# A change to a kernel

A Trainium2 kernel in raw Bass. Each change is traced through the code before it is run; then its result is given, and at the end why.

## The inputs

From the reference program:

~~~python
kernel_name = 'mk_prb_d1_jaxref_r4_40b166'
_drawn_inputs = setup_inputs
def setup_inputs(seed: int=0):
    np.random.seed(seed)
    _w = jnp.asarray
    def _L0_attn_setup():
        import jax, jax.numpy as jnp
        import numpy as np
        import math
        FACTOR = 1
        key = jax.random.key(seed)
        x = jax.random.normal(key, (8, 128, 1024), dtype=jnp.float32)
        return {'x': x}
    _L0_attn_in = _L0_attn_setup()
    def _L0_ffn_setup():
        import jax, jax.numpy as jnp
        import numpy as np
        _TRIPLES = [(1, 2, 3), (1, 4, 5), (1, 7, 6), (2, 4, 6), (2, 5, 7), (3, 4, 7), (3, 6, 5)]
        def _oct_struct():
            S = np.zeros((8, 8, 8), np.float32)
            S[0, 0, 0] = 1.0
            for i in range(1, 8):
                S[0, i, i] = 1.0
                S[i, 0, i] = 1.0
                S[i, i, 0] = -1.0
            for a, b, c in _TRIPLES:
                for x, y, z in ((a, b, c), (b, c, a), (c, a, b)):
                    S[x, y, z] = 1.0
                    S[y, x, z] = -1.0
            return jnp.asarray(S)
        S_OCT = _oct_struct()
        N_EMBD = 1024
        HIDDEN = 2732
        def ternary_dequant(W):
            scale = jnp.mean(jnp.abs(W))
            Wq = scale * jnp.clip(jnp.round(W / scale), -1.0, 1.0)
            return W + jax.lax.stop_gradient(Wq - W)
        def oct_ternary_linear(xp, W):
            Wq = ternary_dequant(W)
            M = jnp.einsum('jik,jod->koid', S_OCT, Wq)
            return jnp.einsum('...id,koid->...ko', xp, M)
        key = jax.random.key(seed)
        k1, k2, k3, k4 = jax.random.split(key, 4)
        B, T = (2, 512)
        d8, h8 = (N_EMBD // 8, HIDDEN // 8)
        std_in = 1.0 / np.sqrt(N_EMBD)
        std_h = 1.0 / np.sqrt(HIDDEN)
        return {'x': jax.random.normal(k1, (B, T, N_EMBD), jnp.float32), 'w_gate': jax.random.normal(k2, (8, h8, d8), jnp.float32) * std_in, 'w_up': jax.random.normal(k3, (8, h8, d8), jnp.float32) * std_in, 'w_down': jax.random.normal(k4, (8, d8, h8), jnp.float32) * std_h}
    _L0_ffn_in = _L0_ffn_setup()
    _d = {'L0_attn_x': _L0_attn_in['x'], 'L0_ffn_w_gate': _L0_ffn_in['w_gate'], 'L0_ffn_w_up': _L0_ffn_in['w_up'], 'L0_ffn_w_down': _L0_ffn_in['w_down']}
    _x0 = _d['L0_attn_x']
    _d['L0_attn_x'] = jax.random.normal(jax.random.fold_in(jax.random.key(seed), 1), (1, 2048, 1024), dtype=_x0.dtype)
    del _x0
    return _d
def setup_inputs(seed=0):
    import zlib
    import numpy as np
    out = dict(_drawn_inputs(seed))
    spreads = {}
    factors = {}
    for name, (base, spread) in spreads.items():
        noise = np.random.default_rng([zlib.crc32(name.encode()), seed]).standard_normal(out[name].shape)
        drawn = base * np.exp(spread * noise) if base else spread * noise
        out[name] = jnp.asarray(drawn.astype(out[name].dtype))
    for name, factor in factors.items():
        out[name] = (out[name] * factor).astype(out[name].dtype)
    return out
~~~

## The kernel

This version passes the check below. Parts that the changes do not touch are left out, as marked.

~~~python
def octonion_ffn_attention_kernel(nc, x, w_gate, w_up, w_down, dft, lag, out):
    import concourse.bass as bass
    from concourse import mybir
    from contextlib import ExitStack
    F32, F16, I32 = mybir.dt.float32, mybir.dt.float16, mybir.dt.int32
    ALU, ACT, AX = mybir.AluOpType, mybir.ActivationFunctionType, mybir.AxisListType
    P = 128
    ROWS, D = x.shape
    NJ, HB, DB = w_gate.shape
    NC = 3
    CH = -(-HB // NC)
    WIDE = tuple(len(range(c, HB, NC)) for c in range(NC))
    T = 256
    NT = T // P
    G = ROWS // T
# ... lines 16 to 18 left out
    XS = 512.0
    HS = 2.0 ** -7
# ... lines 21 to 23 left out
    NL = lag.shape[2]
    NQ = dft.shape[1]
# ... lines 26 to 32 left out
                     ((0, 0, 15), (0, 11, 8), (1, 1, 9), (1, 10, 14), (2, 4, 13), (2, 15, 10), (3, 5, 11), (3, 14, 12)))
    DOWN_TERMS = (((0, 20, 2), (0, 23, 7), (1, 16, 1), (1, 17, 5), (2, 18, 3), (2, 21, 4), (3, 19, 6), (3, 22, 0)),
                  ((0, 21, 2), (0, 24, 4), (1, 19, 0), (1, 20, 7), (2, 22, 5), (2, 23, 1), (3, 18, 6), (3, 25, 3)))
# ... lines 36 to 45 stand in the diff
            units += [("G", g, c, 0)]
            if c == 1 or c == 2 and g < G - 1:
                units += [("N", g - 1, c - 1)]
            units += [("U", g, c, 0)]
            if c and g < G - 1:
                units += [("X", g + 1, c - 1)]
            units += [("G", g, c, 1), ("U", g, c, 1)]
            if c == 2 and g < G - 1:
                units += [("F", g + 1)]
# ... lines 55 to 64 stand in the diff
    halves, free_after = {}, {(G - 1, NC - 1): [("U", G - 2, NC - 1, 1)]}
    spare = [(i, None) for i in range(8)]
    for u in units:
# ... lines 68 to 74 left out
    sum_at, var_at, rstd_at, norm_at, dot_at = {}, {}, {}, {}, {}
    for g in range(2, G):
        a, b = g - 2, g - 1
        sum_at[place["F", b]], sum_at[place["G", b, 0, 0]] = (g, 0), (g, 1)
# ... lines 79 to 94 stand in the diff
    for _, g, t in n_no:
        z_at[place["N", g, t] + (t if g == G - 1 else 1 if t == 0 else 2 if g == G - 2 else 3)] = (g, t)
    bound_at = place["N", G - 1, 1]
    ctx = ExitStack()
    with ctx:
        def sb(name, shape, dt):
            return ctx.enter_context(nc.sbuf_tensor(name, shape, dt))
        def sem(name):
# ... lines 103 to 109 stand in the diff
        hs = sb("hs", [CH, 8, T], F32)
        pk = sb("pk", [P, 2, 2, T], F32)
        bd = sb("bd", [P, 2, 2, T], F32)
# ... lines 113 to 117 left out
        pw = sb("pw", [P, NQ, T], F16)
        dft_sb = sb("dft_sb", [P, NQ, NQ * P], F16)
        lag_sb = sb("lag_sb", [P, NQ, NL], F16)
        ident = sb("ident", [P, P], F32)
        ones = sb("ones", [P, P], F32)
        few = sb("few", [P, 24], F32)
# ... lines 124 to 129 stand in the diff
        r0 = sb("r0", [P, NT], F32)
        rr = sb("rr", [P, NT], F32)
        rs = sb("rs", [P, NTILE], F32)
# ... lines 133 to 140 left out
        stage = [raw[:, 7168:7168 + NJ * NC * DB], raw[:, 10240:10240 + NJ * NC * DB], raw[:, 13312:13312 + NJ * HB]]
        up_stage = [stage[m].rearrange("p (j c d) -> p j c d", j=NJ, c=NC) for m in range(2)]
        down_stage = stage[2].rearrange("p (j h) -> p j h", j=NJ)
# ... lines 144 to 150 stand in the diff
        slow_corr = slow[:, 2 * D:3 * D]
        slow_w = slow[:, 3 * D:4 * D]
# ... lines 153 to 159 left out
        acc = ctx.enter_context(nc.psum_tensor("acc", [P, 4, 2, 512], F32))
        def bank_pair(n, rows=P):
            return acc[0:rows, n % 4, :, :]
        x_in = [sem(f"x_in{t}") for t in range(NT)]; zx_in = [sem(f"zx_in{t}") for t in range(NT)]
        w_in = [sem(f"w_in{m}") for m in range(3)]; tab_in = sem("tab_in"); out_st = sem("out_st")
        const_done = sem("const_done"); pchain = sem("pchain"); zeroed = sem("zeroed"); row_zero = sem("row_zero"); padded = sem("padded"); table_in = sem("table_in")
        abs_done = [sem(f"abs_done{m}") for m in range(3)]
        total_mm = sem("total_mm"); total_read = sem("total_read"); thr_done = [sem(f"thr_done{m}") for m in range(3)]
        wt_mm = sem("wt_mm"); sign_done = sem("sign_done"); tern_done = sem("tern_done"); pairs_done = sem("pairs_done")
# ... lines 169 to 175 stand in the diff
        newton = sem("newton"); ln_done = sem("ln_done"); norm_done = sem("norm_done"); dot_done = sem("dot_done")
        power_done = sem("power_done"); bound_done = sem("bound_done"); z_done = sem("z_done"); tail_mult = sem("tail_mult"); tail_high = sem("tail_high"); tail_odd = sem("tail_odd"); tail_pair = sem("tail_pair"); tail_sum = sem("tail_sum"); tail_ready = sem("tail_ready"); out_done = sem("out_done")
        chain = sem("chain"); flag_sum = sem("flag_sum"); flag_done = sem("flag_done"); dve_tick = sem("dve_tick")
        s_sem = {n: sem("slow_" + n) for n in ("x_in", "ex_in", "dve", "act", "st", "ob")}
        s_lag = sem("slow_lag"); s_add = sem("slow_add")
# ... lines 181 to 183 left out
        def operand(g, c, t, form, level):
            rows = slice(0, WIDE[c])
# ... lines 186 to 200 left out
        def _(sp):
# ... lines 202 to 213 left out
            def load_x(g):
                sp.wait_ge(x_mm, x_no["X", g - 1, 1] + 1)
                sp.wait_ge(dot_done, NT * g)
                for t in range(NT):
                    sp.dma_start(xr[:, t, :], x_rows[NT * g + t, :, :]).then_inc(x_in[t], 16)
# ... lines 219 to 225 stand in the diff
                for t in range(NT):
                    k = NT * g + t
                    sp.wait_ge(out_done, k + 1)
                    sp.dma_start(out_rows[k, :, :], zx[:, t, :]).then_inc(out_st, 16)
# ... lines 230 to 237 left out
        def _(pe):
# ... lines 239 to 257 left out
            def gate_up(n, u, which):
                kind, g, c, Y = u
                wm = wg if kind == "G" else wu
                first = True
                if which == 0:
                    seen = set()
                    for i, (s, slot, form) in enumerate(UP_SPECTRAL[Y]):
                        for level in range(2):
                            last = nc.tensor.matmul(acc[:, n % 4, s // 2, T * (s % 2):T * (s % 2 + 1)], wm[:, c, slot, :],
                                                    xop[:, g % 2, form, level, :], start=s // 2 not in seen, stop=i % 4 == 3 and level == 1)
                            seen.add(s // 2)
                    last.then_inc(spec_mm, 1)
                else:
                    for i, (s, slot, form) in enumerate(UP_TERMS[Y]):
                        for level in range(2):
# ... lines 273 to 278 stand in the diff
                seen = set()
                for c in chunks:
                    if which == 0:
                        pe.wait_ge(h_ready, min(u_no["U", g, c, 1] + 1, LAST))
                        if u_no["U", g, c, 1] == LAST:
                            pe.wait_ge(tail_ready, t + 1)
                    for Y in range(2):
                        for i, (s, slot, form) in enumerate(table[Y]):
                            for level in range(2):
                                at = T * (s % 2) + P * Y
                                last = nc.tensor.matmul(acc[:, n % 4, s // 2, at:at + P], operand(g, c, t, form, level),
# ... lines 290 to 294 left out
            for n in range(N + 2):
                if n < N:
                    u = units[n]
                    kind = u[0]
                    owners = [units[i] for i in range(n - 4, -1, -4) if units[i][0] != "-"]
# ... lines 300 to 317 stand in the diff
                            down(n, u, 0, (0, 1))
                            pe.wait_ge(tail_ready, NT)
                            down(n + 1, units[n + 1], 0, (0,))
# ... lines 321 to 323 left out
                    elif kind == "X":
                        pe.wait_ge(norm_done, NT * u[1] + NT)
                        for i in range(4):
                            for t in range(NT):
                                j = 2 * i + u[2]
                                last = nc.tensor.transpose(acc[:, n % 4, i // 2, T * (i % 2) + P * t:T * (i % 2) + P * (t + 1)],
# ... lines 330 to 342 left out
                    elif kind == "T":
                        _, m, c = u
                        if c == 0:
                            pe.wait_ge(w_in[m], 64 if m < 2 else 16)
                        for j in range(NJ):
                            if m < 2:
                                src, rows, cols = up_stage[m][0:WIDE[c], j, c, :], P, WIDE[c]
                            else:
                                src, rows, cols = down_stage[:, j, c:c + NC * (WIDE[c] - 1) + 1:NC], WIDE[c], DB
                            last = nc.tensor.transpose(acc[0:rows, n % 4, j // 4, P * (j % 4):P * (j % 4) + cols], src,
                                                       ident[0:src.shape[0], 0:src.shape[0]])
                        last.then_inc(wt_mm, 1)
# ... lines 355 to 378 stand in the diff
                if lo == 96:
                    act.wait_ge(row_zero, 1)
                act.dma_start(stage[0][lo:hi, :].rearrange("p (j e) -> p j e", j=NJ),
                              w_gate[:, NC * lo:NC * hi, :].rearrange("j (p c) d -> p j (c d)", c=NC)).then_inc(w_in[0], 16)
# ... lines 383 to 387 left out
            def row_sum(g, t):
                k = NT * g + t
                act.wait_ge(x_in[t], 16 * (g + 1))
                if k:
                    act.wait_ge(sum_done, k)
                if g:
                    act.wait_ge(var_done, NT * g)
                nc.scalar.activation(junk[:, :], xr[:, t, :], ACT.Copy, accum_out=sm[:, k:k + 1]).then_inc(sum_done, 1)
                if t == NT - 1:
                    act.wait_ge(sum_done, k + 1)
                    nc.scalar.activation(nm[:, NT * g:NT * g + NT], sm[:, NT * g:NT * g + NT], ACT.Copy, scale=-1.0 / D).then_inc(mean_done, 1)
            def row_var(g, t):
                k = NT * g + t
                act.wait_ge(mean_done, g + 1)
                act.wait_ge(sum_done, NT * g + NT)
                if k:
                    act.wait_ge(var_done, k)
                nc.scalar.activation(junk[:, :], xr[:, t, :], ACT.Square, bias=nm[:, k:k + 1], accum_out=vr[:, k:k + 1]).then_inc(var_done, 1)
# ... lines 406 to 409 left out
            def absolute(m):
# ... lines 411 to 418 left out
                else:
                    act.wait_ge(abs_done[1], 1)
                    nc.scalar.activation(abs_junk[:, 0:NJ * HB], stage[2], ACT.Abs, accum_out=asum[:, 2, 0:1]).then_inc(abs_done[2], 1)
            def signs(n, u):
                _, m, c = u
                k = t_no[u]
                rows, cols = (P, WIDE[c]) if m < 2 else (WIDE[c], DB)
# ... lines 426 to 433 stand in the diff
                                         ACT.Sign, bias=thr[0:rows, m:m + 1]).then_inc(sign_done, 1)
            def eights(u):
# ... lines 436 to 450 stand in the diff
                    normalise(norm_at[n], 1)
                if n in z_at:
# ... lines 453 to 456 left out
                if n in round_at:
                    u = round_at[n]
                    _, g, c, Y = u
# ... lines 460 to 466 left out
                    nc.scalar.activation(half_of(g, c, NJ + 4 * Y, 0), by_tile(sums), ACT.Copy).then_inc(hhs_done if m < LAST else tail_high, 1)
                if 3 <= n < N + 3 and units[n - 3][0] == "U":
                    u = units[n - 3]
# ... lines 470 to 475 stand in the diff
                        act.wait_ge(tail_pair, 2)
                        h = last_h
                    for v in free_after[g, c]:
                        act.wait_ge(term_mm, prod_no[v] + 1)
                    nc.scalar.activation(half_of(g, c, 4 * Y, 0), by_tile(h), ACT.Copy).then_inc(hhi_done, 1)
# ... lines 481 to 484 left out
                if n < N:
                    u = units[n]
                    kind = u[0]
                    if u == ("T", 0, 0):
                        row_sum(0, 0)
                        row_sum(0, 1)
                        row_var(0, 0)
# ... lines 492 to 498 stand in the diff
                        pair = bank_pair(n)
                        if kind == "X":
                            act.wait_ge(x_mm, x_no[u] + 1)
                            nc.scalar.activation(pk[:, q % 2, :, :], pair[:, :, T:2 * T], ACT.Copy, scale=XS).then_inc(copied, 1)
# ... lines 503 to 509 stand in the diff
                        act.wait_ge(dft_mm, f_no[u] + 1)
# ... lines 511 to 548 stand in the diff
            act.wait_ge(flag_done, 1)
            rows_left = act.value_load(flag[0:1, 0:1])
# ... lines 551 to 563 left out
        def _(dve):
            count = [0]
            def link(ins):
                count[0] += 1
                ins.then_inc(chain, 1)
                dve.wait_ge(chain, count[0])
# ... lines 570 to 574 left out
            def thresholds(n, m):
                dve.wait_ge(total_mm, m + 1)
                nc.vector.tensor_reduce(tot[:, m:m + 1], acc[:, n % 4, 0, 0:2], AX.X, ALU.add).then_inc(total_read, 1)
                dve.wait_ge(total_read, m + 1)
                nc.vector.tensor_scalar_mul(thr[:, m:m + 1], tot[:, m:m + 1], 0.5 / N_W).then_inc(thr_done[m], 1)
                dve.wait_ge(thr_done[m], 1)
# ... lines 581 to 606 stand in the diff
                nc.vector.tensor_tensor(s[:, 0:3:2, :, :], two[:, :, 0, :, :], two[:, :, 1, :, :], ALU.add)
                nc.vector.tensor_tensor(s[:, 1:4:2, :, :], two[:, :, 0, :, :], two[:, :, 1, :, :], ALU.subtract).then_inc(pairs_done, 1)
                dve.wait_ge(pairs_done, k + 1)
                for op, (a, alu) in enumerate(((0, ALU.add), (0, ALU.subtract), (1, ALU.add), (1, ALU.subtract))):
                    if m < 2:
                        dst = (wg, wu)[m][:, c, 4 * op:4 * op + 4, 0:cols].rearrange("p (b v) d -> p b v d", b=2)
                    else:
                        dst = wd[0:rows, 4 * op:4 * op + 4, c, :].rearrange("p (b v) d -> p b v d", b=2)
                    last = nc.vector.tensor_tensor(dst, s[:, a:a + 1, :, :].broadcast_to([rows, 2, 2, cols]), s[:, 2:4, :, :], alu)
                last.then_inc(slots_done, 1)
            def dot(g, t):
                k = NT * g + t
                dve.wait_ge(norm_done, NT * g + NT)
                if k:
                    dve.wait_ge(dot_done, k)
                nc.vector.scalar_tensor_tensor(dj[:, :], xr[:, t, 0:D // 2], 1.0, xr[:, t, D // 2:D], ALU.mult, ALU.mult,
                                               accum_out=dots[:, k:k + 1]).then_inc(dot_done, 1)
# ... lines 624 to 641 left out
            def first_adds(n, u):
                kind, q = u[0], quad_no[u]
                (p0, p1, p2, _), (o1, o3), (b, d) = quad_parts(n, u)
                if kind == "X" and u[2] == 1:
                    b, d = d, b
                dve.wait_ge(copied, q + 1)
                if q >= 2:
                    dve.wait_ge(y_done, 4 * q - 4)
                if kind == "X":
                    nc.vector.scalar_tensor_tensor(b, p2, XS, o3, ALU.mult, ALU.add).then_inc(l1_done, 1)
                    dve.wait_ge(xlo_done, x_no[u] + 1)
                    nc.vector.scalar_tensor_tensor(p1, p0, XS, o1, ALU.mult, ALU.subtract).then_inc(l1_done, 1)
                    nc.vector.scalar_tensor_tensor(d, p2, XS, o3, ALU.mult, ALU.subtract).then_inc(l1_done, 1)
                    dve.wait_ge(l1_done, 4 * q + 2)
                    nc.vector.scalar_tensor_tensor(p0, p0, XS, o1, ALU.mult, ALU.add).then_inc(l1_done, 1)
                else:
                    nc.vector.tensor_tensor(b, p2, o3, ALU.add).then_inc(l1_done, 1)
                    nc.vector.tensor_tensor(p1, p0, o1, ALU.subtract).then_inc(l1_done, 1)
                    nc.vector.tensor_tensor(d, p2, o3, ALU.subtract).then_inc(l1_done, 1)
                    dve.wait_ge(l1_done, 4 * q + 2)
                    nc.vector.tensor_tensor(p0, p0, o1, ALU.add).then_inc(l1_done, 1)
# ... lines 663 to 728 left out
            for n in range(N + 2):
                u = units[n] if n < N else ("",)
                kind = u[0]
                if kind == "X":
                    four = bank_pair(n).rearrange("p b (i t) -> p (b i) t", t=T)
                    at = 4 * u[2]
                    dve.wait_ge(xhi_done, x_no[u] + 1)
                    nc.vector.scalar_tensor_tensor(xop[:, u[1] % 2, at:at + 4, 1, :], four, XS, xop[:, u[1] % 2, at:at + 4, 0, :], ALU.mult, ALU.subtract).then_inc(xlo_done, 1)
                if u == ("T", 0, 0):
                    dve.wait_ge(w_in[0], 64)
                    half = NJ * NC * DB // 2
                    nc.vector.tensor_reduce(asum[0:CH, 0, 0:1], stage[0][0:CH, 0:half], AX.X, ALU.add, apply_absolute_value=True).then_inc(abs_done[0], 1)
                    dve.wait_ge(ln_done, 1)
                    nc.vector.tensor_scalar(xr[:, 1, :], xr[:, 1, :], nm[:, 1:2], rs[:, 1:2], ALU.add, ALU.mult).then_inc(norm_done, 1)
# ... lines 743 to 764 stand in the diff
                        most = D - DB
                        dve.wait_ge(term_mm, prod_no[v] + 1)
                        dve.wait_ge(z_done, n_no[v] + 1)
                        nc.vector.scalar_tensor_tensor(res[:, 0:most], pair[:, 0:most], osc[:, :], res[:, 0:most], ALU.mult, ALU.add)
                        nc.vector.scalar_tensor_tensor(res[:, most:D], pair[:, most:D], nosc[:, :], res[:, most:D], ALU.mult, ALU.add).then_inc(out_done, 1)
                    elif v[0] == "F":
# ... lines 771 to 798 stand in the diff
            rows_left = dve.value_load(flag[0:1, 0:1])
            with dve.If(rows_left > 0):
# ... lines 801 to 853 left out
        def _(pool):
# ... lines 855 to 864 left out
            def rstd(g):
# ... lines 866 to 879 left out
                nc.gpsimd.tensor_tensor(rs[:, two], r0[:, :], rr[:, :], ALU.mult).then_inc(newton, 1)
                pool.wait_ge(newton, 6 * g + 6)
# ... lines 882 to 887 stand in the diff
                _, g, c, Y = u
                if m in rstd_at:
                    rstd(rstd_at[m])
                h = hx[0:CH, m % 4, :, :]
                pool.wait_ge(h_done, m + 1)
# ... lines 893 to 911 left out
    L, P = 1024, 128
# ... lines 913 to 935 left out
~~~

## The check

Each version is built for the chip and then run in the instruction-level simulator with its race detector on. The run must end, and the outputs must be finite and agree with the reference within bounds. A version can fail by a data race, a semaphore race, a deadlock, NaN or inf, wrong values, a read of memory that it has not written, or a refusal by the build. The simulator fills memory that was never written with NaN and refuses most reads of bytes that still belong to an earlier tile.

## Change 1, to the kernel above

~~~diff
--- before.py
+++ after.py
@@ -36,10 +36,18 @@
     UP_EIGHTS = ((16, 0, 1, 1), (17, 1, 3, -1), (20, 4, 2, 1), (22, 6, 2, -1))
     DOWN_EIGHTS = ((16, 0, 4, 1), (20, 4, 2, -1), (22, 6, 2, 1), (24, 0, 2, -1))
     NS, NSD = 24, 26
-    units = [("T", 0, 0), ("S", 0), ("X", 0, 0), ("X", 0, 1), ("T", 1, 0), ("S", 1)]
-    units += [("G", 0, 0, 0), ("G", 0, 0, 1), ("U", 0, 0, 0), ("U", 0, 0, 1), ("T", 0, 1), ("T", 1, 1), ("F", 0)]
-    units += [("G", 0, 1, 0), ("U", 0, 1, 0), ("G", 0, 1, 1), ("U", 0, 1, 1), ("T", 0, 2), ("T", 1, 2)]
-    units += [("X", 1, 0), ("S", 2), ("X", 1, 1)]
+    DIRECTS = 2
+    product = {(0, i): (i, 1) for i in range(NJ)}
+    product.update({(i, 0): (i, 1) for i in range(NJ)})
+    product.update({(i, i): (0, -1) for i in range(1, NJ)})
+    for a, b, c in ((1, 2, 3), (1, 4, 5), (1, 7, 6), (2, 4, 6), (2, 5, 7), (3, 4, 7), (3, 6, 5)):
+        for i, j, k in ((a, b, c), (b, c, a), (c, a, b)):
+            product[i, j], product[j, i] = (k, 1), (k, -1)
+    DIRECT = [sorted(((k // 2, j, 4 * (i % 2) + i // 2 + (NJ if (sign < 0) != (k == 6) else 0)) for (j, i), (k, sign) in product.items() if k % 2 == Y),
+                     key=lambda e: (e[2] // 8, e[2] // 4, e[0])) for Y in range(2)]
+    units = [("T", 0, 0), ("S", 0), ("X", 0, 0), ("X", 0, 1), ("G", 0, 0, 0), ("G", 0, 0, 1), ("T", 1, 0), ("S", 1)]
+    units += [("U", 0, 0, 0), ("F", 0), ("T", 0, 1), ("U", 0, 0, 1), ("T", 1, 1), ("G", 0, 1, 0), ("X", 1, 0), ("G", 0, 1, 1), ("X", 1, 1)]
+    units += [("U", 0, 1, 0), ("T", 0, 2), ("T", 1, 2), ("U", 0, 1, 1), ("S", 2)]
     units += [("G", 0, 2, 0), ("U", 0, 2, 0), ("G", 0, 2, 1), ("U", 0, 2, 1), ("F", 1), ("T", 2, 0), ("T", 2, 1), ("T", 2, 2)]
     for g in range(1, G):
         for c in range(NC):
@@ -55,10 +63,14 @@
     units += [("N", G - 2, 1)] + [("-", i) for i in range(4)] + [("N", G - 1, 0), ("N", G - 1, 1), ("-", 4), ("R",)]
     N = len(units)
     place = {u: n for n, u in enumerate(units)}
-    def rank(kinds):
-        return {u: i for i, u in enumerate(u for u in units if u[0] in kinds)}
+    def is_direct(u):
+        return u[0] in "GU" and u[1] == 0 and u[2] < DIRECTS or u[0] == "T" and u[1] < 2 and u[2] < DIRECTS
+    def rank(kinds, direct=(False, True)):
+        return {u: i for i, u in enumerate(u for u in units if u[0] in kinds and is_direct(u) in direct)}
     prod_no = rank("GUN")
-    quad_no = rank("GUNX")
+    sums_no = rank("GUN", (False,))
+    quad_no = rank("GUNX", (False,))
+    late_no, eights_no = rank("T", (True,)), rank("T", (False,))
     x_no, f_no, t_no, s_no = rank("X"), rank("F"), rank("T"), rank("S")
     g_no, u_no, n_no = rank("G"), rank("U"), rank("N")
     LAST = len(u_no) - 1
@@ -79,16 +91,24 @@
         var_at[place["U", b, 0, 0]], var_at[place["G", b, 0, 1]] = (g, 0), (g, 1)
         rstd_at[u_no["U", b, 0, 0]] = g
         norm_at[place["N", b - 1, 0]] = g
-    dot_at[place["T", 1, 0]], dot_at[place["S", 1]] = (0, 0), (0, 1)
-    sum_at[place["U", 0, 0, 1]], sum_at[place["T", 0, 1]] = (1, 0), (1, 1)
-    var_at[place["T", 1, 1]], var_at[place["F", 0]] = (1, 0), (1, 1)
-    rstd_at[2] = 1
-    norm_at[place["U", 0, 1, 1]] = 1
-    dot_at[place["X", 1, 0]], dot_at[place["S", 2]] = (1, 0), (1, 1)
+    sum_at[place["U", 0, 0, 0]] = var_at[place["U", 0, 0, 0]] = (1, None)
+    rstd_at[0] = 1
+    norm_at[place["U", 0, 0, 1]] = 1
+    slots_at = {place[at]: t for at, t in ((("U", 0, 0, 0), ("T", 0, 0)), (("U", 0, 0, 1), ("T", 1, 0)), (("G", 0, 1, 0), ("T", 0, 1)),
+                                           (("G", 0, 1, 1), ("T", 1, 1)), (("T", 1, 2), ("T", 0, 2)), (("U", 0, 1, 1), ("T", 1, 2)))}
+    eights_at = {place[at]: t for at, t in ((("T", 0, 1), ("T", 0, 0)), (("G", 0, 1, 0), ("T", 1, 0)), (("U", 0, 1, 0), ("T", 0, 1)),
+                                            (("S", 2), ("T", 0, 2)), (("G", 0, 2, 0), ("T", 1, 2)), (("F", 1), ("T", 1, 1)))}
+    silu_at, product_at = {}, {}
+    lags_at = {place[u] + (2 if u[1] else 1): u for u in f_no}
+    x_sums = {place[u] + (3 if u[1] == 0 else 1): u for u in x_no}
+    for u in g_no:
+        silu_at[place[u] + (3 if u == ("G", 0, 0, 1) else 2)] = u
+    for u in u_no:
+        product_at[place[u] + (1 if is_direct(u) else 2)] = u
     round_at, z_at = {}, {}
     for u in u_no:
         _, g, c, Y = u
-        late = 6 if g == 0 or c == 2 else 4 if (c, Y, g) == (1, 0, G - 1) else 5
+        late = 4 + (c == 1 and Y == 1) if is_direct(u) else 6 if g == 0 or c == 2 else 4 if (c, Y, g) == (1, 0, G - 1) else 5
         if (g, c) == (G - 1, NC - 1):
             late = 4 + 3 * (1 - Y)
         round_at[place[u] + late] = u
@@ -103,7 +123,8 @@
             return ctx.enter_context(nc.semaphore(name))
         wg = sb("wg", [P, NC, NS, P], F16)
         wu = sb("wu", [P, NC, NS, P], F16)
-        wd = sb("wd", [CH, NSD, NC, DB], F16)
+        wd = sb("wd", [P, NSD, NC, DB], F16)
+        nx = wd[:, :, :, :].rearrange("p s c d -> p (s c d)")[:, 0:2 * NJ * T].rearrange("p (f l t) -> p f l t", f=NJ, l=2)
         xop = sb("xop", [P, 2, 2 * NJ, 2, T], F16)
         hop = sb("hop", [P, 8, 2 * NJ, 2, P], F16)
         hx = sb("hx", [P, 4, 4, T], F32)
@@ -124,6 +145,7 @@
         asum = few[:, 0:6].rearrange("p (m i) -> p m i", i=2)
         tot, thr = few[:, 6:9], few[:, 9:12]
         gsc, ngsc, hsc, nhsc, osc, nosc, fs = [few[:, i:i + 1] for i in range(12, 19)]
+        gsc4, ngsc4, hsc4, nhsc4 = [few[:, i:i + 1] for i in range(19, 23)]
         sm = sb("sm", [P, NTILE], F32)
         nm = sb("nm", [P, NTILE], F32)
         vr = sb("vr", [P, NTILE], F32)
@@ -144,7 +166,7 @@
         small = zx[:, :, :].rearrange("p t d -> p (t d)").bitcast(F16)
         wt = [small[:, 1024 * i:1024 * (i + 1)].rearrange("p (j d) -> p j d", j=NJ) for i in range(2)]
         tt = [small[:, 2048 + 1024 * i:3072 + 1024 * i].rearrange("p (k v d) -> p k v d", k=4, v=2) for i in range(2)]
-        abs_junk = hx[:, :, :, :].rearrange("p a i t -> p (a i t)").bitcast(F16)
+        abs_junk = hop[:, 0, :, :, :].rearrange("p f l t -> p (f l t)")
         slow = raw
         slow_x = slow[:, 0:D]
         slow_out = slow[:, D:2 * D]
@@ -169,7 +191,7 @@
         slots_done = sem("slots_done"); eights_done = sem("eights_done"); scales_done = sem("scales_done")
         x_mm = sem("x_mm"); spec_mm = sem("spec_mm"); term_mm = sem("term_mm"); dft_mm = sem("dft_mm"); lag_mm = sem("lag_mm"); flag_mm = sem("flag_mm")
         copied = sem("copied"); l1_done = sem("l1_done"); y_done = sem("y_done")
-        xhi_done = sem("xhi_done"); xhs_done = sem("xhs_done"); xlo_done = sem("xlo_done"); x_ready = sem("x_ready"); fold_done = sem("fold_done")
+        xhi_done = sem("xhi_done"); nhi_done = sem("nhi_done"); nlo_done = sem("nlo_done"); late_done = sem("late_done"); xhs_done = sem("xhs_done"); xlo_done = sem("xlo_done"); x_ready = sem("x_ready"); fold_done = sem("fold_done")
         silu_done = sem("silu_done"); h_done = sem("h_done"); hhi_done = sem("hhi_done"); h_free = sem("h_free")
         hpair_done = sem("hpair_done"); hs_done = sem("hs_done"); hhs_done = sem("hhs_done"); h_ready = sem("h_ready")
         sum_done = sem("sum_done"); mean_done = sem("mean_done"); var_done = sem("var_done");
@@ -219,7 +241,7 @@
             load_x(1)
             load_x(2)
             sp.wait_ge(slots_done, len(t_no))
-            sp.wait_ge(eights_done, len(t_no))
+            sp.wait_ge(eights_done, len(eights_no))
             for t in range(NT):
                 sp.dma_start(zx[:, t, :], x_rows[t, :, :]).then_inc(zx_in[t], 16)
             for g in range(G):
@@ -273,6 +295,26 @@
                             last = nc.tensor.matmul(acc[:, n % 4, s // 2, T * (s % 2):T * (s % 2 + 1)], wm[:, c, slot, :],
                                                     xop[:, g % 2, form, level, :], start=False, stop=i % 4 == 3 and level == 1, skip_group_check=True)
                     last.then_inc(term_mm, 1)
+            def direct_unit(n, u, banks):
+                kind, g, c, Y = u
+                wm = wg if kind == "G" else wu
+                terms = [e for e in DIRECT[Y] if e[0] // 2 in banks]
+                seen = set()
+                for i, (s, j, form) in enumerate(terms):
+                    if u == ("G", 0, 0, 0):
+                        if form < NJ:
+                            pe.wait_ge(xlo_done, form // 4 + 1)
+                        else:
+                            pe.wait_ge(nhi_done, form // 4 - 1)
+                            pe.wait_ge(nlo_done, form // 4 - 1)
+                    rest = [e for e in terms[i + 1:] if e[0] // 2 == s // 2]
+                    for level in range(2):
+                        last = nc.tensor.matmul(acc[:, n % 4, s // 2, T * (s % 2):T * (s % 2 + 1)], wm[:, c, 2 * NJ + j, :],
+                                                xop[:, 0, form, level, :] if form < NJ else nx[:, form - NJ, level, :],
+                                                start=s // 2 not in seen, stop=not rest and level == 1)
+                        seen.add(s // 2)
+                if 1 in banks:
+                    last.then_inc(term_mm, 1)
             def down(n, u, which, chunks=range(NC)):
                 _, g, t = u
                 table = DOWN_SPECTRAL if which == 0 else DOWN_TERMS
@@ -300,18 +342,25 @@
                     if owners and kind != "-":
                         bank_free(owners[0])
                     if kind in "GU":
-                        if u[3] == 0 and u[1] == 0:
-                            pe.wait_ge(slots_done, t_no["T", "GU".index(kind), u[2]] + 1)
-                            pe.wait_ge(eights_done, t_no["T", "GU".index(kind), u[2]] + 1)
+                        weights = ("T", "GU".index(kind), u[2])
+                        if is_direct(u):
+                            pe.wait_ge(tern_done, 2 * t_no[weights] + 2)
+                        elif u[3] == 0 and u[1] == 0:
+                            pe.wait_ge(slots_done, t_no[weights] + 1)
+                        elif u[3] == 0 and u[1] == 1:
+                            pe.wait_ge(late_done, len(late_no))
                         if u == ("G", 0, 0, 0):
                             pe.wait_ge(padded, 2)
-                        if kind == "G" and u[2:] == (0, 0):
+                        if kind == "G" and u[1] and u[2:] == (0, 0):
                             pe.wait_ge(x_ready, 2 * u[1] + 2)
-                        gate_up(n, u, 0)
+                        if not is_direct(u):
+                            gate_up(n, u, 0)
+                        else:
+                            direct_unit(n, u, (0,) if u == ("G", 0, 0, 1) else (0, 1))
                     elif kind == "N":
                         if u == ("N", 0, 0):
                             pe.wait_ge(slots_done, len(t_no))
-                            pe.wait_ge(eights_done, len(t_no))
+                            pe.wait_ge(eights_done, len(eights_no))
                         if u[1] < G - 1:
                             down(n, u, 0)
                         elif u[2] == 0:
@@ -355,24 +404,29 @@
                     elif kind == "S":
                         pe.wait_ge(abs_done[u[1]], 2 if u[1] == 0 else 1)
                         nc.tensor.matmul(acc[:, n % 4, 0, 0:2], ones[:, :], asum[:, u[1], :], start=True, stop=True).then_inc(total_mm, 1)
+                        if u[1] == 1:
+                            direct_unit(place["G", 0, 0, 1], ("G", 0, 0, 1), (1,))
                     elif kind == "R":
                         pe.wait_ge(flag_sum, 1)
                         nc.tensor.matmul(acc[:, n % 4, 0, 0:1], ones[:, :], fs[:, :], start=True, stop=True).then_inc(flag_mm, 1)
                 if n >= 2:
                     u = units[n - 2]
-                    if u[0] in "GU":
+                    if u[0] in "GU" and not is_direct(u):
+                        if u[1] == 0 and u[3] == 0:
+                            pe.wait_ge(eights_done, eights_no["T", "GU".index(u[0]), u[2]] + 1)
                         pe.wait_ge(y_done, 4 * quad_no[u] + 4)
                         gate_up(n - 2, u, 1)
                     elif u[0] == "N":
                         pe.wait_ge(y_done, 4 * quad_no[u] + 4)
                         down(n - 2, u, 1)
-                    elif u[0] == "F":
-                        pe.wait_ge(power_done, f_no[u] + 1)
-                        for t in range(NT):
-                            for m in range(NQ):
-                                last = nc.tensor.matmul(acc[:, (n - 2) % 4, 1, NL * t:NL * (t + 1)], pw[:, m, P * t:P * (t + 1)], lag_sb[:, m, :],
-                                                        start=t == 0 and m == 0, stop=t == NT - 1 and m == NQ - 1)
-                        last.then_inc(lag_mm, 1)
+                if n in lags_at:
+                    u = lags_at[n]
+                    pe.wait_ge(power_done, f_no[u] + 1)
+                    for t in range(NT):
+                        for m in range(NQ):
+                            last = nc.tensor.matmul(acc[:, place[u] % 4, 1, NL * t:NL * (t + 1)], pw[:, m, P * t:P * (t + 1)], lag_sb[:, m, :],
+                                                    start=t == 0 and m == 0, stop=t == NT - 1 and m == NQ - 1)
+                    last.then_inc(lag_mm, 1)
         @block.scalar
         def _(act):
             for lo, hi in ((0, 96), (96, 112), (112, 113)):
@@ -426,8 +480,11 @@
                 act.wait_ge(wt_mm, k + 1)
                 act.wait_ge(thr_done[m], 1)
                 if k >= 2:
-                    act.wait_ge(pairs_done, k - 1)
-                    act.wait_ge(eights_done, k - 1)
+                    ahead = [v for v in t_no if t_no[v] == k - 2][0]
+                    act.wait_ge(tern_done, 2 * k - 2)
+                    if ahead[1] == 2:
+                        act.wait_ge(pairs_done, k - 1)
+                        act.wait_ge(eights_done, eights_no[ahead] + 1)
                 for b in range(2):
                     nc.scalar.activation(wt[k % 2][0:rows, 4 * b:4 * b + 4, 0:cols],
                                          acc[0:rows, n % 4, b, :].rearrange("p (j d) -> p j d", j=4)[:, :, 0:cols],
@@ -436,15 +493,18 @@
                 _, m, c = u
                 k = t_no[u]
                 act.wait_ge(tern_done, 2 * k + 2)
+                if m < 2:
+                    act.wait_ge(slots_done, k + 1)
+                if is_direct(u):
+                    act.wait_ge(term_mm, prod_no["GU"[m], 0, c, 1] + 1)
                 for slot, j, count, sign in UP_EIGHTS if m < 2 else DOWN_EIGHTS:
                     if m < 2:
-                        dst = (wg, wu)[m][:, c, slot:slot + count, 0:WIDE[c]]
-                        src = wt[k % 2][:, j:j + count, 0:WIDE[c]]
+                        dst = src = (wg, wu)[m][:, c, slot:slot + count, 0:WIDE[c]]
                     else:
                         dst = wd[0:WIDE[c], slot:slot + count, c, :]
                         src = wt[k % 2][0:WIDE[c], j:j + count, :]
                     last = nc.scalar.activation(dst, src, ACT.Copy, scale=8.0 * sign)
-                last.then_inc(eights_done, 1)
+                last.then_inc(late_done if is_direct(u) else eights_done, 1)
             for n in range(N + 8):
                 if n in norm_at and n < N and units[n][0] == "N":
                     normalise(norm_at[n], 0)
@@ -470,6 +530,8 @@
                     _, g, c, Y = u
                     m = u_no[u]
                     h = hx[0:CH, m % 4, :, :]
+                    if m == 0:
+                        act.wait_ge(abs_done[2], 1)
                     if m < LAST:
                         act.wait_ge(h_done, m + 1)
                     else:
@@ -492,7 +554,16 @@
                         row_var(0, 1)
                         absolute(0)
                         normalise(0, 0)
-                    if kind in "GUNX":
+                    if kind == "X" and u[1] == 0:
+                        act.wait_ge(x_mm, x_no[u] + 1)
+                        nc.scalar.activation(xop[:, 0, 4 * u[2]:4 * u[2] + 4, 0, :], bank_pair(n).rearrange("p b (i t) -> p (b i) t", t=T),
+                                             ACT.Copy, scale=XS).then_inc(xhi_done, 1)
+                    elif u == ("G", 0, 0, 0):
+                        for Y in range(2):
+                            act.wait_ge(xlo_done, Y + 1)
+                            nc.scalar.activation(pk[:, Y, :, :], bank_pair(place["X", 0, Y])[:, :, T:2 * T], ACT.Copy, scale=XS).then_inc(copied, 1)
+                            nc.scalar.activation(nx[:, 4 * Y:4 * Y + 4, 0, :], xop[:, 0, 4 * Y:4 * Y + 4, 0, :], ACT.Copy, scale=-1.0).then_inc(nhi_done, 1)
+                    elif kind in "GUNX" and not is_direct(u):
                         q = quad_no[u]
                         if q >= 2:
                             act.wait_ge(l1_done, 4 * q - 4)
@@ -503,7 +574,7 @@
                             nc.scalar.activation(xop[:, u[1] % 2, 4 * u[2]:4 * u[2] + 4, 0, :], pair.rearrange("p b (i t) -> p (b i) t", t=T),
                                                  ACT.Copy, scale=XS).then_inc(xhi_done, 1)
                         else:
-                            act.wait_ge(spec_mm, prod_no[u] + 1)
+                            act.wait_ge(spec_mm, sums_no[u] + 1)
                             rows = P if kind == "N" else CH
                             nc.scalar.activation(pk[0:rows, q % 2, :, :], pair[0:rows, :, T:2 * T], ACT.Copy).then_inc(copied, 1)
                     if kind == "F":
@@ -511,38 +582,45 @@
                         nc.scalar.activation(pw[:, :, :].rearrange("p m t -> p (m t)"), acc[:, n % 4, 0, :], ACT.Square, scale=POWER).then_inc(power_done, 1)
                     if u == ("T", 1, 0):
                         absolute(1)
-                    if u == ("G", 0, 0, 0):
+                    if u == ("T", 1, 1):
                         absolute(2)
-                if 1 <= n <= N and units[n - 1][0] == "X":
-                    u = units[n - 1]
+                if n in x_sums:
+                    u = x_sums[n]
                     act.wait_ge(y_done, 4 * quad_no[u] + 4)
                     nc.scalar.activation(xop[:, u[1] % 2, NJ + 4 * u[2]:NJ + 4 * u[2] + 4, 0, :],
-                                         bank_pair(n - 1).rearrange("p b (i t) -> p (b i) t", t=T), ACT.Copy).then_inc(xhs_done, 1)
-                if 2 <= n < N + 2 and units[n - 2][0] == "G":
-                    u = units[n - 2]
+                                         bank_pair(place[u]).rearrange("p b (i t) -> p (b i) t", t=T), ACT.Copy).then_inc(xhs_done, 1)
+                if n in silu_at:
+                    u = silu_at[n]
                     m = g_no[u]
-                    pair = bank_pair(n - 2, CH)
+                    pair = bank_pair(place[u], CH)
+                    pos, neg = (gsc4, ngsc4) if is_direct(u) else (gsc, ngsc)
                     act.wait_ge(term_mm, prod_no[u] + 1)
                     if m >= 4:
                         act.wait_ge(h_free, m - 3)
                     if m == 0:
                         act.wait_ge(scales_done, 1)
-                        act.wait_ge(abs_done[2], 1)
                     four = pair.rearrange("p b (i t) -> p (b i) t", t=T)
                     if u[3] == 0:
-                        nc.scalar.activation(hx[0:CH, m % 4, 0:3, :], four[:, 0:3, :], ACT.Silu, scale=gsc[0:CH, :])
-                        nc.scalar.activation(hx[0:CH, m % 4, 3, :], four[:, 3, :], ACT.Silu, scale=ngsc[0:CH, :]).then_inc(silu_done, 1)
+                        nc.scalar.activation(hx[0:CH, m % 4, 0:3, :], four[:, 0:3, :], ACT.Silu, scale=pos[0:CH, :])
+                        nc.scalar.activation(hx[0:CH, m % 4, 3, :], four[:, 3, :], ACT.Silu, scale=neg[0:CH, :]).then_inc(silu_done, 1)
                     else:
-                        nc.scalar.activation(hx[0:CH, m % 4, :, :], four, ACT.Silu, scale=gsc[0:CH, :]).then_inc(silu_done, 1)
+                        nc.scalar.activation(hx[0:CH, m % 4, :, :], four, ACT.Silu, scale=pos[0:CH, :]).then_inc(silu_done, 1)
                 if 1 <= n <= N:
                     u = units[n - 1]
                     if u[0] == "T":
                         signs(n - 1, u)
-                        eights(u)
+                        if u[1] == 2:
+                            eights(u)
+                if n in eights_at:
+                    eights(eights_at[n])
                 if n in sum_at:
-                    row_sum(*sum_at[n])
+                    g, t = sum_at[n]
+                    for t in range(NT) if t is None else (t,):
+                        row_sum(g, t)
                 if n in var_at:
-                    row_var(*var_at[n])
+                    g, t = var_at[n]
+                    for t in range(NT) if t is None else (t,):
+                        row_var(g, t)
                 if n in norm_at and n < N and units[n][0] != "N":
                     normalise(norm_at[n], 0)
                     normalise(norm_at[n], 1)
@@ -581,26 +659,35 @@
             def up_scales():
                 nc.vector.tensor_scalar_mul(gsc[:, :], thr[:, 0:1], 0.5 / XS)
                 nc.vector.tensor_scalar_mul(ngsc[:, :], thr[:, 0:1], -0.5 / XS)
+                nc.vector.tensor_scalar_mul(gsc4[:, :], thr[:, 0:1], 2.0 / XS)
+                nc.vector.tensor_scalar_mul(ngsc4[:, :], thr[:, 0:1], -2.0 / XS)
                 link(nc.vector.reciprocal(hsc[:, :], thr[:, 0:1]))
-                link(nc.vector.tensor_scalar_mul(nhsc[:, :], hsc[:, :], -HS / (8.0 * XS)))
+                nc.vector.tensor_scalar_mul(nhsc[:, :], hsc[:, :], -HS / (8.0 * XS))
+                nc.vector.tensor_scalar_mul(hsc4[:, :], hsc[:, :], HS / (2.0 * XS))
+                link(nc.vector.tensor_scalar_mul(nhsc4[:, :], hsc[:, :], -HS / (2.0 * XS)))
                 nc.vector.tensor_scalar_mul(hsc[:, :], hsc[:, :], HS / (8.0 * XS)).then_inc(scales_done, 1)
                 dve.wait_ge(scales_done, 1)
             def out_scales():
                 link(nc.vector.tensor_scalar(osc[:, :], thr[:, 0:1], thr[:, 1:2], 2.0 / HS, ALU.mult, ALU.mult))
                 link(nc.vector.tensor_tensor(osc[:, :], osc[:, :], thr[:, 2:3], ALU.mult))
                 link(nc.vector.tensor_scalar_mul(nosc[:, :], osc[:, :], -1.0))
-            def weight_slots(n, u):
+            def weights_of(u):
+                _, m, c = u
+                rows, cols = (P, WIDE[c]) if m < 2 else (WIDE[c], DB)
+                return rows, cols, (wg, wu)[m][:, c, 2 * NJ:3 * NJ, 0:cols] if m < 2 else wt[t_no[u] % 2][0:rows, :, 0:cols]
+            def ternary(n, u):
                 _, m, c = u
                 k = t_no[u]
-                rows, cols = (P, WIDE[c]) if m < 2 else (WIDE[c], DB)
-                val = wt[k % 2][0:rows, :, 0:cols]
+                rows, cols, val = weights_of(u)
                 for b in range(2):
                     dve.wait_ge(sign_done, 2 * k + b + 1)
-                    if k >= 2 and b == 0:
-                        dve.wait_ge(eights_done, k - 1)
                     nc.vector.scalar_tensor_tensor(val[:, 4 * b:4 * b + 4, :],
                                                    acc[0:rows, n % 4, b, :].rearrange("p (j d) -> p j d", j=4)[:, :, 0:cols],
-                                                   thr[0:rows, m:m + 1], val[:, 4 * b:4 * b + 4, :], ALU.is_gt, ALU.min).then_inc(tern_done, 1)
+                                                   thr[0:rows, m:m + 1], wt[k % 2][0:rows, 4 * b:4 * b + 4, 0:cols], ALU.is_gt, ALU.min).then_inc(tern_done, 1)
+            def weight_slots(u):
+                _, m, c = u
+                k = t_no[u]
+                rows, cols, val = weights_of(u)
                 dve.wait_ge(tern_done, 2 * k + 2)
                 two = val.rearrange("p (b i v) d -> p b i v d", b=2, i=2)
                 s = tt[k % 2][0:rows, :, :, 0:cols]
@@ -743,22 +830,30 @@
                 if n in norm_at and kind == "N":
                     dot(norm_at[n], 0)
                     dot(norm_at[n], 1)
-                if kind and kind in "GUNX":
+                if u in quad_no and (kind != "X" or u[1]):
                     first_adds(n, u)
-                if kind == "X":
+                if kind == "X" and u[1]:
                     second_adds(n, u)
-                if n >= 2:
-                    v = units[n - 2]
+                if n in (place["G", 0, 0, 0], place["G", 0, 0, 1]):
+                    v = ("X", 0, u[3])
+                    first_adds(place[v], v)
+                    second_adds(place[v], v)
+                if n in product_at:
+                    v = product_at[n]
+                    at = place[v]
                     if v[0] == "U":
                         m = u_no[v]
                         dve.wait_ge(term_mm, prod_no[v] + 1)
                         dve.wait_ge(silu_done, m + 1)
                         if m < LAST:
-                            nc.vector.scalar_tensor_tensor(hx[0:CH, m % 4, :, :], hx[0:CH, m % 4, :, :], (hsc, nhsc)[v[3]][0:CH, :],
-                                                           bank_pair(n - 2, CH).rearrange("p b (i t) -> p (b i) t", t=T), ALU.mult, ALU.mult).then_inc(h_done, 1)
+                            scale = ((hsc4, nhsc4) if is_direct(v) else (hsc, nhsc))[v[3]]
+                            nc.vector.scalar_tensor_tensor(hx[0:CH, m % 4, :, :], hx[0:CH, m % 4, :, :], scale[0:CH, :],
+                                                           bank_pair(at, CH).rearrange("p b (i t) -> p (b i) t", t=T), ALU.mult, ALU.mult).then_inc(h_done, 1)
                         else:
                             split_last(v)
-                    elif v[0] == "N":
+                if n >= 2:
+                    v = units[n - 2]
+                    if v[0] == "N":
                         _, g, t = v
                         pair = bank_pair(n - 2).rearrange("p b e -> p (b e)")
                         res = zx[:, t, :]
@@ -771,28 +866,33 @@
                         dve.wait_ge(lag_mm, f_no[v] + 1)
                         nc.vector.tensor_reduce(dmin[:, NT * v[1]:NT * v[1] + NT], acc[:, (n - 2) % 4, 1, :].rearrange("p (t l) -> p t l", t=NT),
                                                 AX.X, ALU.min).then_inc(bound_done, 1)
-                if kind and kind in "GUN":
+                if u in sums_no:
                     second_adds(n, u)
                 if kind == "S":
                     thresholds(n, u[1])
-                    if u[1] == 0:
-                        up_scales()
                     if u[1] == 2:
                         out_scales()
                 if kind == "R":
                     dve.wait_ge(flag_mm, 1)
                     nc.vector.tensor_copy(flag[:, :], acc[:, n % 4, 0, 0:1]).then_inc(flag_done, 1)
-                if 1 <= n <= N:
+                if n in x_sums:
+                    v = x_sums[n]
+                    at = NJ + 4 * v[2]
+                    if v == ("X", 0, 1):
+                        up_scales()
+                    dve.wait_ge(xhs_done, x_no[v] + 1)
+                    nc.vector.tensor_tensor(xop[:, v[1] % 2, at:at + 4, 1, :], bank_pair(place[v]).rearrange("p b (i t) -> p (b i) t", t=T),
+                                            xop[:, v[1] % 2, at:at + 4, 0, :], ALU.subtract).then_inc(x_ready, 1)
+                    if v[2] == 1 and v[1] < 2:
+                        dot(v[1], 0)
+                        dot(v[1], 1)
+                if 1 <= n <= N and units[n - 1][0] == "T":
                     v = units[n - 1]
-                    if v[0] == "X":
-                        at = NJ + 4 * v[2]
-                        dve.wait_ge(xhs_done, x_no[v] + 1)
-                        nc.vector.tensor_tensor(xop[:, v[1] % 2, at:at + 4, 1, :], bank_pair(n - 1).rearrange("p b (i t) -> p (b i) t", t=T),
-                                                xop[:, v[1] % 2, at:at + 4, 0, :], ALU.subtract).then_inc(x_ready, 1)
-                    if v[0] == "T":
-                        weight_slots(n - 1, v)
-                if n in dot_at:
-                    dot(*dot_at[n])
+                    ternary(n - 1, v)
+                    if v[1] == 2:
+                        weight_slots(v)
+                if n in slots_at:
+                    weight_slots(slots_at[n])
                 if n == bound_at:
                     bound()
             dve.wait_ge(flag_done, 1)
@@ -882,6 +982,9 @@
                 nc.gpsimd.tensor_tensor(nmrs[:, two], nm[:, two], rs[:, two], ALU.mult)
                 nc.gpsimd.tensor_scalar_add(onep[:, two], rs[:, two], 1.0).then_inc(ln_done, 1)
             rstd(0)
+            for Y in range(2):
+                pool.wait_ge(xlo_done, Y + 1)
+                nc.gpsimd.tensor_scalar(nx[:, 4 * Y:4 * Y + 4, 1, :], xop[:, 0, 4 * Y:4 * Y + 4, 1, :], -1.0, None, ALU.mult).then_inc(nlo_done, 1)
             for u, m in u_no.items():
                 if m == LAST:
                     break
~~~

### Trace

1. The hunks, in order.
 - Unit list reordered: DIRECTS = 2, product tables, DIRECT[Y].
 - rank gets a direct filter: sums_no, quad_no, late_no, eights_no.
 - Schedule tables: slots_at, eights_at, lags_at, x_sums, silu_at, product_at, `late`.
 - `wd` grows to P rows and `nx` is laid over it; four new scale columns take `few` 19 to 22; `abs_junk` moves from `hx` to `hop[:, 0]`.
 - Semaphores nhi_done, nlo_done and late_done; SP waits on eights_done change.
 - PE: direct_unit, new weight waits, second bank of G(0,0,1) issued inside S 1, lag matmuls moved.
 - ACT: signs, eights, the hhi block's new wait, X of g = 0, `nx` high part, absolute(2) moved, silu scales.
 - DVE: scales, ternary split from weight_slots, moved X adds, products, dots.
 - Pool: `nx` low part.

2. The start of the list by index: 0 T00, 1 S0, 2 X00, 3 X01, 4 G000, 5 G001, 6 T10, 7 S1, 8 U000, 9 F0, 10 T01, 11 U001, 12 T11, 13 G010, 14 X10, 15 G011, 16 X11, 17 U010, 18 T02, 19 T12, 20 U011, 21 S2, 22 G020, 23 U020, 24 G021, 25 U021, 26 F1, 27 to 29 T20, T21, T22.

3. Is the direct product algebraically right? The product table maps (weight j, input i) to (k, sign), matching S[j,i,k]. Input i lies at form `4 * (i % 2) + i // 2`, which is where X places component 2i+Y. For k = 6 the sign is flipped, and silu applies `neg` to slot 3 of Y = 0. The direct psum is XS·q·x, so gate = 2·thr/XS, which is `gsc4`. The old path has 0.5·thr/XS on four times that, and hsc4 = HS/(2·XS) is likewise four times hsc. The values agree.

4. Are the PSUM flags right in direct_unit? `start=s // 2 not in seen` sets start once per bank of the pair. The Trainium skill's PSUM page says a first_mm matmul clears bits over the whole 2 KiB bank, so the other half then overwrites on its first visit. G001 fills bank 0 of its pair at n = 5 and bank 1 at n = 7, each with its own start. term_mm rises only after bank 1, in order 1, 2, 3 and so on. This closes.

5. Is `nx` filled before G000 reads it? ACT writes the high part at n = 4 with nhi_done; Pool writes the low part with nlo_done. Forms 8 to 11 wait for 1 and forms 12 to 15 for 2, from `form // 4 - 1`. The k = 0 products include negative terms for even and odd i, so G000 meets both waits and later direct units follow on the PE queue. `nx` takes 4096 of 9984 elements of `wd`. The first `wd` write follows wt_mm of T20 at n = 27, after U011 at n = 20; the skill states that matmuls complete in program order. This closes.

6. Does the in-place scaling of slots 16 to 23 meet a direct read? eights waits for `slots_done, k + 1` and for term_mm of the last direct user: T00 at n = 10 waits for 2, T10 at 13 for 4, T01 at 17 for 6, T11 at 26 for 8. The slots order is T00, T10, T01, T11, T02, T12, which matches t_no. eights_done counts T02, T12, T20, T21, T22, five in all, and G(1,·,·,0) waits for four of late_done. The `wt` reuse is held by tern_done 2k−2, and where the unit ahead is of matrix 2 by pairs_done and eights_done too. All hold.

7. Are the X adds for g = 0 placed so that T10 can take bank pair 2? ACT raises copied for both X units at n = 4. DVE does the X00 adds at n = 4 and those of X01 at n = 5. ACT takes x_sums for X00 at n = 5 and for X01 at n = 6, with y_done 4 and 8. No cycle shows; bank_free is left out.

8. Does `abs_junk` fit in its new home? `hop[:, 0]` holds 16 × 2 × 128 = 4096 f16 elements; its uses need at most 3072 and 8 × 341 = 2728. Its first proper writer is the half_of copy of h, so the diff adds, in the hhi block,
 `if m == 0:` / `act.wait_ge(abs_done[2], 1)`.
 The question is whether that semaphore can have risen by then.

9. The block's guard is `if 3 <= n < N + 3 and units[n - 3][0] == "U":` with `u = units[n - 3]`. The first U unit is U000 with place 8 and u_no 0, so the block first runs at n = 11 and issues the wait on ACT's queue there.

10. Who raises abs_done[2]? The printed producer is in absolute, also ACT: `nc.scalar.activation(abs_junk[:, 0:NJ * HB], stage[2], ACT.Abs, accum_out=asum[:, 2, 0:1]).then_inc(abs_done[2], 1)`. It used to be called at G000; the diff calls it under `if u == ("T", 1, 1): absolute(2)`, with u = units[n] and T11 at place 12. It is therefore issued at n = 12, behind the wait at n = 11. Even in one iteration the hhi block stands above the `if n < N` block.

11. Could another engine raise it? DVE's printed share is for matrix 0 only, `then_inc(abs_done[0], 1)`, and S 0 alone waits for 2; S 2 waits for 1, which the ACT instruction supplies. A second producer would leave that count odd against its consumer. DVE and Pool show no other.

12. Is the wait reached? Before it ACT needs nothing from T11: h_done for U000 comes later, and the U000 direct unit needs tern_done 4 from T10, signed on ACT at n = 7. So ACT arrives at n = 11 and stops at abs_done[2] = 0. The Trainium skill calls the ScalarE queue strict FIFO, so absolute(2) behind it cannot start.

13. What follows from the stall? signs for T01 runs at the end of n = 11, behind the wait, so tern_done stays at 4 and DVE waits on sign_done. G010 on PE needs `tern_done` 2·2+2 = 6 and stops. Pool waits for products that never come. S 2 waits for abs_done[2] itself. No engine can free ACT.

14. Weighing: the algebra, flags, `nx` overlay and eights ordering held where they are printed. The new abs_done[2] wait stands ahead of its only printed producer in ACT's own stream on every schedule, so the forecast is a hang. No earlier fault was found on the printed lines.

Verdict before the run: it deadlocks (chance of passing: 3 in 100).

### Result

The version deadlocked.

~~~text
DeadlockException: Deadlock detected!
simulate(): machine quiescent with 49 timeline(s) still parked — deadlock:
  core 0 I-11164: parked on SemWait { wait: SyncWait { sync_type: semaphore, id: 149, ant_name: Some("hhi_done"), wait_mode: sem_ge_imm, wait_value: Some(1), wait_reg: None }, receive_overhead_ns: 35 }
  core 0 I-549: parked on SemWait { wait: SyncWait { sync_type: semaphore, id: 125, ant_name: Some("tern_done"), wait_mode: sem_ge_imm, wait_value: Some(6), wait_reg: None }, receive_overhead_ns: 29 }
~~~

## Trying a fix

Step 10 found it. `tern_done` at 6 is the count that G010 needs from T01, whose signs sit on ACT behind the `abs_done[2]` wait at n = 11; `hhi_done` at 1 is the increment behind that same wait. `absolute(2)`, moved to T11, must be issued before n = 11.

~~~diff
--- before.py
+++ after.py
@@ -583,5 +583,5 @@
                     if u == ("T", 1, 0):
                         absolute(1)
-                    if u == ("T", 1, 1):
+                    if u == ("T", 0, 1):
                         absolute(2)
                 if n in x_sums:
~~~

T01 has place 10, so ACT issues `absolute(2)` one iteration before the wait, after `absolute(1)` at n = 6. The wait stays and still orders the scratch writes in `hop[:, 0]` before the first copy of h. The new risk is a wait in the left-out head of `absolute`, likely only the load of `w_down`, which the earlier version already met at G000. A fault later in the reordered schedule may have been hidden by the hang. Chance of passing: 88 in 100.

The patched version passed the check.

The run confirms that issuing `absolute(2)` one iteration ahead of the wait ends the hang, and that the hang hid no later fault that the check finds. The patched version was not run on a chip. The patch cures the fault: the wait stays, and no part of the change is given up. By the printed lines the call could also stand under `("U", 0, 0, 0)`, place 8; that was not run. The forecast guessed at the left-out head of `absolute`.

## Why change 1 failed

ACT may wait only for a semaphore that another engine raises or that ACT itself raises earlier in its stream. The rule of program order on one engine comes from the code and the skill's strict FIFO for ScalarE; by it a chip would hang too; not run. Before the change, silu m = 0 held the wait, two iterations after `absolute(2)` at `("G", 0, 0, 0)`.

The trace in hindsight. The forecast was right. Steps 9 and 10 decided it.

Step 13 is false in "Pool waits for products that never come". The first product does come: DVE issues it at n = 9, with `term_mm` 3 and `silu_done` 1 reachable, so `h_done` reaches 1. What never comes is ACT's copy and its `hhi_done`, and then the next product, which DVE would issue at n = 12, behind its stop at n = 11.

Step 11 rested partly on left-out lines of `absolute`; the result supports it. The doubt about `bank_free` in step 7 is settled as far as the check goes, since the patched version leaves those lines as they were and passed.

To carry over. When a wait, or the instruction on the same engine that raises its semaphore, is moved, compare the loop iteration of the two and their order within it: a wait issued ahead of its only increment in one in-order stream never ends.
